# A change to a kernel

A Trainium2 kernel in raw Bass. Each change is traced through the code before it is run; then its result is given, and at the end why.

## The inputs

From the reference program:

~~~python
kernel_name = 'mk_conv_seq_d2_conv_nchw256_r2_78722a'
~~~

The reference program's inputs, by name, type and shape:

~~~text
x: float32 [16, 128, 32, 32]
L0_conv_ln1_g: float32 [128]
L0_conv_ln1_b: float32 [128]
L0_conv_qkv_w: float32 [384, 128]
L0_conv_qkv_b: float32 [384]
L0_conv_proj_w: float32 [128, 128]
L0_conv_proj_b: float32 [128]
L0_conv_rpb_table: float32 [225, 8]
L0_conv_ln2_g: float32 [128]
L0_conv_ln2_b: float32 [128]
L0_conv_w1: float32 [512, 128]
L0_conv_b1: float32 [512]
L0_conv_w2: float32 [128, 512]
L0_conv_b2: float32 [128]
L0_conv_rpi: int32 [64, 64]
L1_conv_in_w: float32 [128, 128, 1, 1]
L1_conv_in_b: float32 [128]
L1_conv_out_w: float32 [128, 128, 1, 1]
L1_conv_out_b: float32 [128]
L1_conv_dilh_w: float32 [128, 1, 1, 7]
L1_conv_dilv_w: float32 [128, 1, 7, 1]
L1_conv_pyr_w: float32 [4, 32, 4, 3, 3]
L1_conv_pyr_b: float32 [4, 32]
L1_conv_fuse_w: float32 [128, 1, 1, 1]
L1_conv_fuse_b: float32 [128]
L1_conv_dw11_w: float32 [128, 1, 1, 1]
L1_conv_dw11_b: float32 [128]
L1_conv_cr_w: float32 [3, 128, 1, 3, 3]
L1_conv_cr_b: float32 [3, 128]
L1_conv_batt_w1: float32 [16, 128, 1, 1]
L1_conv_batt_b1: float32 [16]
L1_conv_batt_w2: float32 [5, 16, 1, 1]
L1_conv_batt_b2: float32 [5]
L1_conv_conv_w: float32 [128, 128, 1, 1]
L1_conv_conv_b: float32 [128]
L1_conv_fac_w: float32 [128, 128, 1, 1]
L1_conv_fac_b: float32 [128]
L1_conv_fgm_w1: float32 [128, 128, 1, 1]
L1_conv_fgm_b1: float32 [128]
L1_conv_fgm_w2: float32 [128, 128, 1, 1]
L1_conv_fgm_b2: float32 [128]
L1_conv_fgm_alpha: float32 [128, 1, 1]
L1_conv_fgm_beta: float32 [128, 1, 1]
L1_conv_fgm_boost: float32 [128, 1, 1]
L1_conv_vis_w: float32 [1, 128, 3, 3]
L1_conv_vis_b: float32 [1]
L1_conv_base_weights: float32 [5]
~~~

## The kernel

This version passes the check below. Parts that the changes do not touch are left out, as marked.

~~~python
from contextlib import ExitStack
import numpy as np
import concourse.bass as bass
from concourse import mybir
F32 = mybir.dt.float32
I32 = mybir.dt.int32
ALU = mybir.AluOpType
ACT = mybir.ActivationFunctionType
AX = mybir.AxisListType
IMAGES, C, SIDE = 16, 128, 32
TOK = SIDE * SIDE
P = 128
CH = TOK // P
HALF = TOK // 2
WS, HEADS = 8, 8
WT = WS * WS
HD = C // HEADS
WIN = TOK // WT
PAIRS = WIN // 2
# ... lines 20 to 107 left out
def swin_conv_kernel(nc, x, cols, rows, mats, cons, rel_index, out):
    with ExitStack() as ctx:
# ... lines 110 to 138 left out
        rel_bias = sb("rel_bias", HEADS * WT)
        boost = sb("boost", CH, C)
        base = sb("base", ROUTES)
        dc_b2 = sb("dc_b2", P)
        tiny = sb("tiny", 8)
        x_in = sb("x_in", TOK)
        xw = sb("xw", TOK)
        attn_out = xw
        xT = sb("xT", CH, C)
        x1T = xT
        resT = sb("resT", CH, C)
        nT = sb("nT", CH, C)
        nC = sb("nC", TOK)
        qC, kC = sb("qC", TOK), sb("kC", TOK)
        k_heads = sb("k_heads", WIN, HEADS, WT)
        hidden = k_heads[:, 0:8].rearrange("p a h k -> p (a h k)").rearrange("p (f t) -> p f t", f=FC)
        v_pair = sb("v_pair", WIN, HP, 2, HD)
        score = sb("score", 2, HEADS, WT)
        prob = sb("prob", 2, HEADS * WT)
        probT = sb("probT", 2, HP, P)
# ... lines 159 to 165 stand in the diff
        hv, py = sb("hv", SIDE, SIDE), sb("py", SIDE, SIDE)
        xs = sb("xs", TOK)
        xe, xo = sb("xe", TOK), sb("xo", TOK)
        fft = sb("fft", 4, TOK)
        fa, fb, fc, fd = (fft[:, k] for k in range(4))
        relu = fb
        edge_half, edge = sb("edge_half", 256), sb("edge", SIDE, SIDE)
        axis_part = sb("axis_part", SIDE, SIDE)
        edge_cut = axis_part
        y_out = sb("y_out", TOK)
        sums = sb("sums", 4)
        vec = sb("vec", 16)
        batt_wide = sb("batt_wide", P)
        route = sb("route", 4, ROUTES)
        cr_scaled = sb("cr_scaled", 3, 9)
        cr_bias = sb("cr_bias", 3)
        mix = sb("mix", 8)
        bank = [ctx.enter_context(nc.psum_tensor(f"bank{i}", [P, HALF], F32)) for i in range(8)]
        loaded = sem("loaded")
        weights_raw_used = sem("weights_raw_used")
# ... lines 186 to 268 left out
        w_sb = sem("w_sb")
        r2_ps = sem("r2_ps")
        ge_sb = sem("ge_sb")
        go_sb = sem("go_sb")
# ... lines 273 to 290 left out
        hv_sb = sem("hv_sb")
        py_sb = sem("py_sb")
        part_sb = sem("part_sb")
        part_added = sem("part_added")
        gated_sb = sem("gated_sb")
        mixed_sb = sem("mixed_sb")
        relu_sb = sem("relu_sb")
        out_ps = sem("out_ps")
        out_sb = sem("out_sb")
        def grid(ap):
            return ap.rearrange("p (h w) -> p h w", w=SIDE)
        def natural_windows(ap, a):
            return ap.rearrange("p (a r b s) -> p a b r s", a=4, r=WS, b=4)[:, a]
        def windows(ap, a):
            return ap[:, 256 * a:256 * a + 256].rearrange("p (b r s) -> p b r s", b=4, r=WS)
        xs_hw = xs.rearrange("p (w h) -> p h w", w=SIDE)
        act_in = act[:, PAD:PAD + SIDE, PAD:PAD + SIDE]
        DVE_HEADS, ACT_HEADS = range(0, 5), range(5, HEADS)
        def head_mask(h):
            at = CONS["head_mask"][0] + h
# ... lines 311 to 317 stand in the diff
            sp.dma_start(cons_sb[:], cons).then_inc(loaded, 16)
            sp.dma_start(mats_sb[:], mats).then_inc(loaded, 16)
            sp.dma_start(cols_sb[:], cols).then_inc(loaded, 16)
            sp.dma_start(rows_sb[:], rows.broadcast_to([P, NROWS])).then_inc(loaded, 16)
            sp.dma_start(k_heads[:, 0:8].rearrange("p a h k -> p (a h k)").bitcast(I32),
                         rel_index.broadcast_to([P, WT * WT])).then_inc(loaded, 16)
            sp.dma_start(x_in[:], x[0]).then_inc(x_loaded, 16)
            def load(i):
                sp.wait_ge(xw_ready, i)
                sp.dma_start(x_in[:], x[i]).then_inc(x_loaded, 16)
            def store(n):
                sp.wait_ge(out_sb, 2 * n + 2)
                sp.dma_start(out[n], y_out[:]).then_inc(stored, 16)
            load(1)
            with sp.Fori(0, IMAGES - 2) as n:
                load(n + 2)
                store(n)
            store(IMAGES - 2)
            store(IMAGES - 1)
            sp.wait_ge(stored, 16 * IMAGES)
        @block.tensor
        def _(pe):
# ... lines 340 to 349 left out
            oh = [k_heads[:, 8:16].rearrange("p a h k -> p (a h k)"), fft[:].rearrange("p a t -> p (a t)")]
# ... lines 351 to 359 left out
            def turn4(dst, src, k):
                for c in range(4):
                    at = (4 * k + c) * P
                    last = pe.transpose(dst[:, c * P:(c + 1) * P], src[:, at:at + P], ident)
                return last
            def multiply4(dst, src, k, weights, first=None):
                for c in range(4):
                    at = (4 * k + c) * P
                    rhs = first if first is not None and at == 0 else weights
                    last = pe.matmul(dst[:, c * P:(c + 1) * P], src[:, at:at + P], rhs, start=True, stop=True)
# ... lines 370 to 381 left out
            def queries_keys(i):
                for k in range(2):
                    pe.wait_ge(xT_sb, 2 * i + k + 1)
                    pe.wait_ge(nC_sb, 2 * i + k + 1)
                    pe.matmul(bank[k][:], w_qkv[:, 0:C], nC[:, HALF * k:HALF * k + HALF],
                              start=True, stop=True).then_inc(q_ps, 1)
                for k in range(2):
                    pe.matmul(bank[2 + k][:], w_qkv[:, C:2 * C], nC[:, HALF * k:HALF * k + HALF],
                              start=True, stop=True).then_inc(k_ps, 1)
            def v(i):
                wv = w_qkv[:, 2 * C:3 * C].rearrange("p (g e d) -> p e g d", g=HP, e=2)
                for k in range(2):
                    pe.wait_ge(q_sb, 2 * i + k + 1)
                    for w in range(8):
                        t = nC[:, (8 * k + w) * WT:(8 * k + w + 1) * WT]
# ... lines 397 to 400 left out
            def scores(i, j):
# ... lines 402 to 409 left out
                for e in range(2):
                    w = 2 * j + e
                    last = pe.matmul(bank[2 + j % 2][64 * e:64 * e + 64, :], qC[:, w * WT:(w + 1) * WT],
                                     k_heads[:, w].rearrange("p h k -> p (h k)"), start=True, stop=True)
# ... lines 414 to 438 left out
            def n2_transposes(i, k):
                pe.wait_ge(n2T_sb, 2 * i + k + 1)
                pe.wait_ge(pT_sb, 8 * i + 8)
                pe.wait_ge(o_sb, 2 * i + 2)
                turn4(bank[k], nT_flat, k).then_inc(n2T_ps, 1)
            def mlp(i):
                def up(t):
                    k, f = divmod(t, FC)
                    b = (2, 3, 0, 1, 2, 3, 1, 2)[t]
                    if t < 2:
                        pe.wait_ge(x1_sb, 2 * i + t + 1)
                    elif t < 4:
                        pe.wait_ge(n2C_sb, 2 * i + t - 1)
                    else:
                        pe.wait_ge(up_sb, 8 * i + (1, 2, 4, 5)[t - 4])
                    pe.wait_ge(n2C_sb, 2 * i + k + 1)
                    pe.matmul(bank[b][:], w_up[:, f * P:(f + 1) * P], nC[:, HALF * k:HALF * k + HALF],
                              start=True, stop=True).then_inc(up_ps, 1)
                def down(k):
                    b = (0, 3)[k]
                    pe.wait_ge(up_sb, 8 * i + 4 + 4 * k)
                    for c in range(4):
                        pe.matmul(bank[b][:, c * P:(c + 1) * P], x1T[:, 4 * k + c], ident, is_transpose=True,
                                  start=(c == 0), stop=False)
                    for f in range(FC):
# ... lines 464 to 470 stand in the diff
                up(7)
                down(1)
            def in_conv(n):
                for k in range(2):
                    pe.wait_ge(xm_sb, 2 * n + k + 1)
                    pe.wait_ge(bo_sb, 2 * n)
                    pe.matmul(bank[4 + k][:], mat("in"), xm[:, HALF * k:HALF * k + HALF],
                              start=True, stop=True).then_inc(in_ps, 1)
            def tap(rows0, nrows, dil, t):
                y, x_ = rows0 + PAD + (t // 3 - 1) * dil, PAD + (t % 3 - 1) * dil
                return act[:, y:y + nrows, x_:x_ + SIDE]
            def edge_conv(n):
                pe.wait_ge(act_sb, 2 * n + 2)
                pe.wait_ge(out_sb, 2 * n)
                for t in range(9):
                    for q in range(4):
                        last = pe.matmul(bank[7][32 * q:32 * q + 32, 0:256], w_vis[:, t], tap(8 * q, 8, 1, t),
                                         start=(t == 0), stop=(t == 8))
                last.then_inc(edge_ps, 1)
            def gap_products(n):
# ... lines 491 to 509 left out
            def pyramid(n, k, taps):
                pe.wait_ge(act_sb, 2 * n + 2)
                for t in taps:
# ... lines 513 to 515 left out
                if taps[-1] == 8:
# ... lines 517 to 567 left out
            def last_even(n):
                for k in range(2):
                    pe.wait_ge(te_sb, 2 * n + k + 1)
                    multiply4(bank[6 + k], fc, k, con("idft_h")).then_inc(be_ps, 1)
            def last_odd(n):
                for k in range(2):
                    pe.wait_ge(to_sb, 2 * n + k + 1)
                    multiply4(bank[4 + k], fd, k, con("idft_h")).then_inc(bo_ps, 1)
            def out_conv(n):
                for k in range(2):
                    pe.wait_ge(relu_sb, n + 1)
                    pe.wait_ge(be_sb, 2 * n + k + 1)
                    pe.matmul(bank[6 + k][:], mat("out"), relu[:, HALF * k:HALF * k + HALF],
                              start=True, stop=True).then_inc(out_ps, 1)
            def conv_early(n, j):
                if j == 0:
                    pyramid(n, 1, range(0, 4))
                elif j == 1:
                    pyramid(n, 1, range(4, 9))
                elif j == 2:
                    dft_rows(n)
                elif j == 3:
# ... lines 590 to 601 stand in the diff
                elif j == 2:
# ... lines 603 to 612 stand in the diff
                queries_keys(i)
                v(i)
                scores(i, 0)
                scores(i, 1)
                for j in range(PAIRS):
                    prob_transposes(i, j)
                    if j + 2 < PAIRS:
                        scores(i, j + 2)
                    values(i, j)
# ... lines 622 to 628 stand in the diff
                x_transposes(i)
                edge_conv(n)
                gap_products(n)
                pyramid(n, 0, range(0, 3))
                n_transposes(i)
                mid_products(n)
                queries_keys(i)
                edge_spread(n)
                v(i)
                scores(i, 0)
                scores(i, 1)
                pyramid(n, 0, range(3, 9))
                for j in range(PAIRS):
                    if j == PAIRS - 1:
                        project(i, 0)
                    conv_early(n, j)
                    prob_transposes(i, j)
                    if j + 2 < PAIRS:
                        scores(i, j + 2)
                    conv_late(n, j)
                    values(i, j)
# ... lines 650 to 656 stand in the diff
                in_conv(n)
                edge_conv(n)
                gap_products(n)
                pyramid(n, 0, range(0, 9))
                mid_products(n)
                edge_spread(n)
                for j in range(PAIRS):
                    conv_early(n, j)
                    conv_late(n, j)
                last_odd(n)
                out_conv(n)
            swin_only(0)
            with pe.Fori(0, IMAGES - 1) as n:
                both(n, n + 1)
            conv_only(IMAGES - 1)
        @block.vector
        def _(dve):
            dve.memset(ones[:], 1.0)
            dve.memset(eps[:], LN_EPS)
            dve.memset(cut_bias[:], 1.3)
            dve.memset(y_out[:, P:2 * P], 0.0)
            dve.wait_ge(loaded, 16 * LOADS)
            index = k_heads[:, 0:8].rearrange("p a h k -> p (a h k)").bitcast(I32)
            oh = [k_heads[:, 8:16].rearrange("p a h k -> p (a h k)"), fft[:].rearrange("p a t -> p (a t)")]
# ... lines 681 to 685 left out
            dve.tensor_scalar(fuse_bias[:], col("pyr_b"), col("fuse_w"), col("fuse_b"), ALU.mult, ALU.add)
            dve.tensor_scalar(two_b1[:], row("fgm_b1"), 2.0, None, ALU.mult)
            dve.tensor_scalar(dc_b2[:], row("fgm_b2"), float(TOK), None, ALU.mult)
            for g in range(CH):
                at = CONS["high"][0] + g
                dve.tensor_scalar(boost[:, g], row("boost"), cons_sb[:, at:at + 1], 1.0, ALU.mult, ALU.add)
            dve.tensor_reduce(tiny[:, 0:1], row("base"), AX.X, ALU.max)
            dve.drain()
            dve.tensor_scalar(base[:], row("base"), tiny[:, 0:1], None, ALU.subtract).then_inc(setup_z, 1)
            dve.wait_ge(fold_ps, 1)
            scale = float(HD) ** -0.5
            dve.tensor_scalar(fold_b[:, 0:1], bank[0][:, 0:1], col("q_b"), scale, ALU.add, ALU.mult)
            dve.tensor_scalar(fold_b[:, 1:2], bank[0][:, 1:2], col("k_b"), None, ALU.add)
            dve.tensor_scalar(fold_b[:, 2:3], bank[0][:, 2:3], col("v_b"), None, ALU.add)
            dve.tensor_tensor(fold_b[:, 3:3 + FC], bank[0][:, 3:3 + FC],
                              cols_sb[:, COLS["b1"][0]:COLS["b1"][0] + FC], ALU.add)
            dve.drain()
            dve.tensor_scalar(y_out[:, 0:P], ones[:], fold_b[:, 2:3], None, ALU.mult)\
               .then_inc(v_wide_ready, 1)
            dve.tensor_scalar(w_qkv[:, 0:C], w_qkv[:, 0:C], col("ln1_g"), scale, ALU.mult, ALU.mult)
# ... lines 706 to 708 left out
            dve.tensor_reduce(tiny[:, 1:2], base[:], AX.X, ALU.add)
            dve.drain()
            dve.reciprocal(tiny[:, 2:3], tiny[:, 1:2])
            dve.drain()
            dve.tensor_scalar(base[:], base[:], tiny[:, 2:3], None, ALU.mult)
            dve.wait_ge(shift_ps, 1)
            dve.tensor_tensor(proj_shift[:], bank[1][:, 0:P], row("proj_b"), ALU.add)
            dve.wait_ge(rel_ps, 1)
            dve.tensor_copy(rel_bias[:], bank[2][:])
            dve.drain()
            dve.sem_inc(setup_dve, 1)
            def norm_stats(source, done, chunks=range(CH)):
                for c in chunks:
                    dve.bn_stats(stats[:, c], source(c))
                dve.drain()
# ... lines 724 to 726 left out
            def normalise(source, done, chunks=range(CH)):
                part = slice(chunks[0], chunks[-1] + 1)
                dve.reciprocal(rstd[:, part], std[:, part])
                dve.drain()
# ... lines 731 to 743 left out
            def keys(i):
                for k in range(2):
                    dve.wait_ge(k_ps, 2 * i + k + 1)
                    dve.wait_ge(kh_act, i)
                    dve.tensor_scalar(kC[:, HALF * k:HALF * k + HALF], bank[2 + k][:], fold_b[:, 1:2], None,
                                      ALU.add).then_inc(k_sb, 1)
            def key_heads(i):
                dve.drain()
                dve.wait_ge(down_ps, 2 * i)
                for h in DVE_HEADS:
                    last = dve.tensor_scalar(k_heads[:, :, h], kC.rearrange("p (w k) -> p w k", w=WIN),
                                             head_mask(h), None, ALU.mult)
                last.then_inc(kh_dve, 1)
            def bias_max(i, j):
# ... lines 758 to 760 left out
                dve.tensor_tensor(score[:, j % 2].rearrange("p h k -> p (h k)"), bank[2 + j % 2][:], rel_bias[:],
                                  ALU.add).then_inc(s_biased, 1)
                dve.drain()
                dve.tensor_reduce(row_max[:, j % 2], score[:, j % 2], AX.X, ALU.max).then_inc(s_max, 1)
            def row_sums(i, j):
                dve.wait_ge(s_exp, 8 * i + j + 1)
                dve.tensor_reduce(row_sum[:, j % 2], score[:, j % 2], AX.X, ALU.add)
                dve.drain()
                dve.reciprocal(row_inv[:, j % 2], row_sum[:, j % 2]).then_inc(s_inv, 1)
            def residual_stats(i, k):
                dve.wait_ge(proj_ps, 2 * i + k + 1)
                dve.wait_ge(res_sb, i + 1)
                dve.tensor_tensor(x1T[:, 4 * k:4 * k + 4].rearrange("p c d -> p (c d)"), bank[2 + k][:],
                                  resT[:, 4 * k:4 * k + 4].rearrange("p c d -> p (c d)"), ALU.add)\
                   .then_inc(x1_sb, 1)
                dve.drain()
# ... lines 777 to 780 left out
            def swin_out(i, k):
# ... lines 782 to 784 left out
                for a in range(2):
                    last = dve.tensor_scalar(natural_windows(xm[:], 2 * k + a), windows(bank[(0, 3)[k]][:], a),
                                             col("b2"), None, ALU.add)
                last.then_inc(xm_sb, 1)
            def gap(n):
                dve.wait_ge(act_sb, 2 * n + 2)
                dve.tensor_scalar(vec[:, 0:1], sums[:, 0:1], sums[:, 1:2], 1.0 / TOK, ALU.add, ALU.mult)\
                   .then_inc(gap_sb, 1)
            def attention_vectors(n):
                dve.wait_ge(gap_ps, n + 1)
                dve.wait_ge(abs_sb, n + 1)
                dve.tensor_scalar(vec[:, 1:2], bank[6][:, 0:1], col("fac_b"), None, ALU.add)
                dve.tensor_scalar(vec[0:BATT, 4:5], bank[6][0:BATT, 1:2], col("batt_b1")[0:BATT], 0.0,
                                  ALU.add, ALU.max)
                dve.drain()
                dve.tensor_scalar(vec[:, 2:3], vec[:, 1:2], -1.0, None, ALU.mult)
                dve.tensor_scalar(batt_wide[0:BATT], ones[0:BATT], vec[0:BATT, 4:5], None, ALU.mult)
                dve.drain()
                dve.tensor_tensor(vec[:, 3:4], vec[:, 1:2], vec[:, 2:3], ALU.max)
                dve.drain()
                dve.tensor_scalar(vec[:, 5:6], sums[:, 2:3], vec[:, 3:4], 1.0 / TOK, ALU.mult, ALU.mult)\
                   .then_inc(mid_sb, 1)
            def scaled_input(n):
                dve.wait_ge(mid_ps, n + 1)
                dve.tensor_tensor(route[:, 0], bank[6][:, 8:8 + ROUTES], row("batt_b2"), ALU.add)\
                   .then_inc(route_z, 1)
                dve.tensor_scalar(vec[:, 6:7], bank[6][:, 2:3], col("conv_b"), vec[:, 3:4], ALU.add, ALU.mult)
                dve.drain()
                dve.tensor_scalar(xs[:], xs[:], vec[:, 6:7], None, ALU.mult).then_inc(xs_sb, 1)
            def route_logits(n):
                dve.wait_ge(route_e, n + 1)
                dve.tensor_tensor(route[:, 2], route[:, 1], base[:], ALU.mult)
                dve.drain()
                dve.tensor_reduce(vec[:, 7:8], route[:, 2], AX.X, ALU.max)
                dve.drain()
                dve.tensor_scalar(route[:, 0], route[:, 2], vec[:, 7:8], None, ALU.subtract)\
                   .then_inc(route_d, 1)
            def route_weights(n):
                dve.wait_ge(route_f, n + 1)
                dve.tensor_reduce(vec[:, 8:9], route[:, 1], AX.X, ALU.add)
                dve.drain()
                dve.reciprocal(vec[:, 9:10], vec[:, 8:9])
                dve.drain()
                cw = route[:, 3]
                dve.tensor_scalar(cw, route[:, 1], vec[:, 9:10], None, ALU.mult)
                dve.drain()
                dve.wait_ge(py_sb, n)
                at = COLS["cr_w"][0]
                dve.tensor_tensor(cr_scaled[:], cols_sb[:, at:at + 27].rearrange("p (a t) -> p a t", a=3),
# ... lines 834 to 840 left out
                dve.drain()
                dve.tensor_tensor(mix[:, 4:5], cr_bias[:, 0:1], cr_bias[:, 1:2], ALU.add).then_inc(cw_sb, 1)
            def taps(n, which):
                for t in which:
                    a, k = divmod(t, 9)
                    src = (hor, ver)[a][:, k // 3:k // 3 + SIDE, k % 3:k % 3 + SIDE]
                    dve.drain()
                    if t == 9:
                        dve.wait_ge(axis_sb, 2 * n + 2)
                    if t == 0:
                        dve.wait_ge(axis_sb, 2 * n + 1)
                        dve.wait_ge(relu_sb, n)
                        last = dve.tensor_scalar(hv[:], src, cr_scaled[:, a, k:k + 1], mix[:, 4:5], ALU.mult, ALU.add)
                    else:
                        last = dve.scalar_tensor_tensor(hv[:], src, cr_scaled[:, a, k:k + 1], hv[:], ALU.mult,
                                                        ALU.add)
                    if t == 17:
                        last.then_inc(hv_sb, 1)
            def boosted(n):
                for k in range(2):
                    dve.wait_ge(w_ps, 2 * n + k + 1)
                    dve.wait_ge(t_ps, 2 * n + 2)
                    last = dve.tensor_tensor(fb[:, HALF * k:HALF * k + HALF], bank[6 + k][:],
                                             boost[:, 4 * k:4 * k + 4].rearrange("p g c -> p (g c)"), ALU.mult)
                last.then_inc(w_sb, 1)
                dve.drain()
                dve.tensor_tensor(fb[0:1, 0:C], fb[0:1, 0:C], dc_b2[0:1], ALU.add).then_inc(w_sb, 1)
            def odd_product(n):
                for k in range(2):
                    h = slice(HALF * k, HALF * k + HALF)
                    dve.wait_ge(r2_ps, 2 * n + k + 1)
                    dve.tensor_tensor(fd[:, h], bank[4 + k][:], fb[:, h], ALU.mult).then_inc(go_sb, 1)
            def mix_input(n):
                dve.wait_ge(abs_sb, n + 1)
                dve.scalar_tensor_tensor(grid(xm[:]), act_in, mix[:, 0:1], grid(xm[:]), ALU.mult, ALU.add)
                dve.drain()
                dve.scalar_tensor_tensor(grid(xm[:]), xs_hw, mix[:, 3:4], grid(xm[:]), ALU.mult, ALU.add)\
                   .then_inc(xm_mixed, 1)
            def mixture(n):
                dve.wait_ge(gated_sb, n + 1)
                dve.wait_ge(mag_sb, n + 1)
# ... lines 882 to 892 stand in the diff
                keys(i)
                key_heads(i)
                bias_max(i, 0)
                bias_max(i, 1)
                for j in range(PAIRS):
                    row_sums(i, j)
                    if j + 2 < PAIRS:
                        bias_max(i, j + 2)
                residual_stats(i, 0)
                norm2(i, 0)
                residual_stats(i, 1)
                norm2(i, 1)
                swin_out(i, 0)
                swin_out(i, 1)
            def both(n, i):
                gap(n)
                norm1_stats(i)
                attention_vectors(n)
                norm1(i)
                scaled_input(n)
                keys(i)
                key_heads(i)
                route_logits(n)
                route_weights(n)
                mix_input(n)
                taps(n, range(0, SLOT_TAPS[0]))
                bias_max(i, 0)
# ... lines 920 to 928 stand in the diff
                norm2(i, 1)
                taps(n, range(SLOT_TAPS[PAIRS], 18))
                swin_out(i, 0)
                mixture(n)
                swin_out(i, 1)
            def conv_only(n):
                gap(n)
                attention_vectors(n)
                scaled_input(n)
                route_logits(n)
                route_weights(n)
# ... lines 940 to 945 stand in the diff
            swin_only(0)
            with dve.Fori(0, IMAGES - 1) as n:
                both(n, n + 1)
            conv_only(IMAGES - 1)
        @block.scalar
        def _(act_):
            act_.wait_ge(setup_z, 1)
            act_.activation(base[:], base[:], ACT.Exp).then_inc(setup_exp, 1)
            act_.wait_ge(setup_dve, 1)
            act_.wait_ge(zeroed, 1)
            def to_windows(i):
                act_.wait_ge(x_loaded, 16 * i + 16)
                act_.wait_ge(proj_ps, 2 * i)
                for a in range(4):
                    last = act_.activation(windows(xw[:], a), natural_windows(x_in[:], a), ACT.Copy)
                last.then_inc(xw_ready, 1)
            def x_copy(i):
                for k in range(2):
                    act_.wait_ge(xT_ps, 2 * i + k + 1)
                    act_.wait_ge(down_ps, 2 * i)
                    act_.activation(xT[:, 4 * k:4 * k + 4].rearrange("p c d -> p (c d)"), bank[k][:], ACT.Copy)\
                        .then_inc(xT_sb, 1)
            def deviation1(i):
                act_.wait_ge(ln1_var, i + 1)
                act_.activation(std[:], mv[:, :, 1], ACT.Sqrt, bias=eps[:]).then_inc(ln1_std, 1)
            def deviation2(i, k):
                act_.wait_ge(ln2_var, 2 * i + k + 1)
                act_.activation(std[:, 4 * k:4 * k + 4], mv[:, 4 * k:4 * k + 4, 1], ACT.Sqrt, bias=eps[:])\
                    .then_inc(ln2_std, 1)
            def copy(dst, src):
                return act_.activation(dst, src, ACT.Copy)
            def half(ap, k):
                return ap[:, HALF * k:HALF * k + HALF]
            def n_copy(i):
                for k in range(2):
                    act_.wait_ge(nT_ps, 2 * i + k + 1)
                    copy(half(nC, k), bank[2 + k][:]).then_inc(nC_sb, 1)
            def n2_copy(i, k):
                act_.wait_ge(n2T_ps, 2 * i + k + 1)
                act_.wait_ge(py_sb, i)
                copy(half(nC, k), bank[k][:]).then_inc(n2C_sb, 1)
            def queries(i):
                for k in range(2):
                    act_.wait_ge(q_ps, 2 * i + k + 1)
                    act_.activation(qC[:, HALF * k:HALF * k + HALF], bank[k][:], ACT.Identity, bias=fold_b[:, 0:1])\
                        .then_inc(q_sb, 1)
            def key_heads(i):
                act_.wait_ge(k_sb, 2 * i + 2)
                act_.wait_ge(down_ps, 2 * i)
                for h in ACT_HEADS:
                    last = act_.activation(k_heads[:, :, h], kC.rearrange("p (w k) -> p w k", w=WIN), ACT.Copy,
                                           scale=head_mask(h))
                last.then_inc(kh_act, 1)
            def v_copy(i):
                for k in range(2):
                    act_.wait_ge(v_ps, 2 * i + k + 1)
                    for e in range(2):
                        dst = v_pair[64 * e:64 * e + 64, 8 * k:8 * k + 8, :, e].rearrange("p w g d -> p (w g) d")
                        src = bank[k][64 * e:64 * e + 64, :].rearrange("p (w d) -> p w d", d=HD)
                        last = act_.activation(dst, src, ACT.Copy)
                    last.then_inc(v_sb, 1)
            def exponent(i, j):
                act_.wait_ge(s_sub, 8 * i + j + 1)
                act_.activation(score[:, j % 2].rearrange("p h k -> p (h k)"),
                                score[:, j % 2].rearrange("p h k -> p (h k)"), ACT.Exp).then_inc(s_exp, 1)
            def prob_copy(i, j):
                act_.wait_ge(pT_ps, 8 * i + j + 1)
                act_.activation(probT[:, j % 2].rearrange("p g t -> p (g t)"), bank[0][:], ACT.Copy)\
                    .then_inc(pT_sb, 1)
            def attention_copy(i, k):
                act_.wait_ge(o_ps, 8 * i + 4 * k + 4)
                act_.activation(attn_out[:, HALF * k:HALF * k + HALF], bank[1][:], ACT.Copy).then_inc(o_sb, 1)
# ... lines 1018 to 1030 left out
            def magnitudes(n):
                act_.drain()
# ... lines 1033 to 1047 left out
                    act_.wait_ge(gated_sb, n)
                    act_.activation(edge[:, 16 * k:16 * k + 16], bank[6 + k].rearrange("p (h w) -> p h w", w=SIDE),
                                    ACT.Identity, bias=ones[:, 0:1]).then_inc(edge_sb, 1)
            def edge_cuts(n):
                act_.drain()
                act_.wait_ge(axis_sb, 2 * n + 2)
                act_.activation(edge_cut[:], edge[:], ACT.Identity, bias=cut_bias[:], scale=-0.3).then_inc(cut_sb, 1)
            def pyr_copy(n, k):
                act_.wait_ge(pyr_ps, 2 * n + k + 1)
                act_.wait_ge(py_sb, n)
                act_.activation(pyr[:, 1 + 16 * k:17 + 16 * k, 1:1 + SIDE],
                                bank[4 + k].rearrange("p (h w) -> p h w", w=SIDE), ACT.Identity, bias=fuse_bias[:],
                                scale=col("fuse_w")).then_inc(pyr_sb, 1)
            def pyr_tap(n, k):
                src = pyr[:, k // 3:k // 3 + SIDE, k % 3:k % 3 + SIDE]
                if k == 0:
                    act_.drain()
                    act_.wait_ge(gated_sb, n)
                    act_.wait_ge(cw_sb, n + 1)
                    act_.activation(py[:], src, ACT.Identity, bias=cr_bias[:, 2:3], scale=cr_scaled[:, 2, 0:1])\
                        .then_inc(part_sb, 1)
# ... lines 1069 to 1075 stand in the diff
            def rows_of(ps):
                return ps.rearrange("c (b a) -> c b a", a=SIDE)
            def square(dst, ps, k):
                to = dst.rearrange("c (h j w) -> c j h w", j=CH, w=4)[:, 4 * k:4 * k + 4]
                return act_.activation(to, ps.rearrange("c (j h w) -> c j h w", j=4, w=4), ACT.Square)
            def x2_copy(n):
                for k in range(2):
                    act_.wait_ge(x2_ps, 2 * n + k + 1)
                    copy(half(fa, k), bank[6 + k][:]).then_inc(x2_sb, 1)
            def row_spectrum_copy(n):
                for k in range(2):
                    act_.wait_ge(h_ps, 2 * n + k + 1)
                    copy(other_order(fb, k), rows_of(bank[4 + k])).then_inc(h_sb, 1)
            def spectrum_turn_copy(n):
                for k in range(2):
                    act_.wait_ge(t_ps, 2 * n + k + 1)
                    copy(half(fa, k), bank[6 + k][:]).then_inc(t_sb, 1)
            def r_even_copy(n):
                for k in range(2):
                    act_.wait_ge(r1_ps, 2 * n + k + 1)
# ... lines 1096 to 1113 left out
            def square_even(n):
                for k in range(2):
                    act_.wait_ge(be_ps, 2 * n + k + 1)
                    square(fa, bank[6 + k], k).then_inc(be_sb, 1)
            def square_odd(n):
                for k in range(2):
                    act_.wait_ge(bo_ps, 2 * n + k + 1)
                    square(fb, bank[4 + k], k).then_inc(bo_sb, 1)
            def magnitude(n):
                act_.wait_ge(sq_sb, n + 1)
                act_.activation(fa, fa, ACT.Sqrt).then_inc(mag_sb, 1)
            def rectify(n):
                act_.wait_ge(mixed_sb, n + 1)
                act_.activation(grid(relu), hv[:], ACT.Relu, bias=mix[:, 1:2]).then_inc(relu_sb, 1)
            def out_copy(n):
                for k in range(2):
                    act_.wait_ge(out_ps, 2 * n + k + 1)
                    act_.wait_ge(stored, 16 * n)
                    act_.activation(y_out[:, HALF * k:HALF * k + HALF], bank[6 + k][:], ACT.Identity,
                                    bias=col("out_b")).then_inc(out_sb, 1)
            def conv_early(n, j):
                if j == 0:
                    pyr_copy(n, 0)
                elif j == 2:
# ... lines 1138 to 1149 stand in the diff
                    x2_copy(n)
                elif j == 2:
# ... lines 1152 to 1161 stand in the diff
            def swin_only(i):
                to_windows(i)
                x_copy(i)
                deviation1(i)
                n_copy(i)
                queries(i)
                key_heads(i)
                v_copy(i)
                exponent(i, 0)
                exponent(i, 1)
                for j in range(PAIRS):
                    prob_copy(i, j)
                    if j + 2 < PAIRS:
                        exponent(i, j + 2)
                    if j == 4:
                        attention_copy(i, 0)
                deviation2(i, 0)
                attention_copy(i, 1)
                n2_copy(i, 0)
                deviation2(i, 1)
                n2_copy(i, 1)
                mlp_gelu(i)
            def both(n, i):
# ... lines 1185 to 1190 left out
                edge_sigmoid(n)
                route_sigmoid(n)
                queries(i)
                key_heads(i)
                route_exponent(n)
                v_copy(i)
                edge_copy(n)
                exponent(i, 0)
                exponent(i, 1)
                for j in range(PAIRS):
                    conv_early(n, j)
                    prob_copy(i, j)
                    if j == 4:
                        attention_copy(i, 0)
                    conv_late(n, j)
                    if j + 2 < PAIRS:
                        exponent(i, j + 2)
                    pyr_taps(n, j)
                deviation2(i, 0)
                attention_copy(i, 1)
# ... lines 1211 to 1216 stand in the diff
                rectify(n)
                out_copy(n)
            def conv_only(n):
                in_gelu(n)
                magnitudes(n)
                edge_sigmoid(n)
                route_sigmoid(n)
                route_exponent(n)
                edge_copy(n)
                for j in range(PAIRS):
# ... lines 1227 to 1232 stand in the diff
                out_copy(n)
            swin_only(0)
            with act_.Fori(0, IMAGES - 1) as n:
                both(n, n + 1)
            conv_only(IMAGES - 1)
        @block.gpsimd
        def _(pool):
            pool.memset(act[:], 0.0)
            for padded in (hor, ver, pyr):
                pool.memset(padded[:], 0.0)
            pool.memset(v_pair[:], 0.0)
            pool.drain()
            pool.sem_inc(zeroed, 1)
            pool.wait_ge(setup_dve, 1)
            def residual_in(i):
                pool.wait_ge(xT_sb, 2 * i + 2)
                pool.sem_inc(pool_turns)
                pool.wait_ge(x1_sb, 2 * i)
                pool.sem_inc(pool_turns)
                pool.tensor_tensor(resT[:], xT[:], proj_shift[:].unsqueeze(1).broadcast_to([P, CH, C]), ALU.add)\
                    .then_inc(res_sb, 1)
            def less_max(i, j):
                pool.wait_ge(s_max, 8 * i + j + 1)
                pool.sem_inc(pool_turns)
                pool.tensor_tensor(score[:, j % 2], score[:, j % 2],
                                   row_max[:, j % 2].unsqueeze(2).broadcast_to([P, HEADS, WT]), ALU.subtract)\
                    .then_inc(s_sub, 1)
# ... lines 1260 to 1271 left out
            def axis_conv(n, a, offsets):
                dst, name = ((hor, "dilh"), (ver, "dilv"))[a]
                body = dst[:, 1:1 + SIDE, 1:1 + SIDE]
                for off in offsets:
# ... lines 1276 to 1290 left out
                    pool.drain()
                    pool.tensor_scalar(axis_part[part], of, weight, 1.0, ALU.mult, ALU.mult)
                    pool.drain()
                    last = pool.tensor_tensor(body[part], body[part], axis_part[part], ALU.add)
# ... lines 1295 to 1305 left out
                                   two[:, :, 31:16:-1].unsqueeze(3).broadcast_to([P, 2, 15, 2]), op)
                return pool.tensor_tensor(d[:, 0, :, 0:2], two[:, :, 0:17:16], two[:, :, 0:17:16], op)
            def even_odd(n):
                pool.wait_ge(xs_sb, n + 1)
                pool.sem_inc(pool_turns)
                pool.wait_ge(r2_ps, 2 * n)
                pool.sem_inc(pool_turns)
                mirrored(xe[:], ALU.add).then_inc(xe_sb, 1)
                mirrored(xo[:], ALU.subtract).then_inc(xo_sb, 1)
            def even_bias(n):
                pool.wait_ge(r1_sb, 2 * n + 2)
                pool.sem_inc(pool_turns)
                f = fc.rearrange("p (g c) -> p g c", g=CH)
                pool.tensor_tensor(f, f, two_b1[:].unsqueeze(1).broadcast_to([P, CH, C]), ALU.add)
            def even_product(n):
                pool.wait_ge(w_sb, 2 * n + 2)
                pool.sem_inc(pool_turns)
                pool.drain()
                pool.tensor_tensor(fc, fc, fb, ALU.mult).then_inc(ge_sb, 1)
            def add_part(n, k):
# ... lines 1326 to 1332 stand in the diff
            def gate_pyramid(n):
                pool.wait_ge(cut_sb, n + 1)
                pool.sem_inc(pool_turns)
                pool.wait_ge(xm_mixed, n + 1)
                pool.sem_inc(pool_turns)
                pool.tensor_tensor(py[:], py[:], edge_cut[:], ALU.mult)
                pool.drain()
                pool.tensor_tensor(py[:], py[:], grid(xm[:]), ALU.add).then_inc(pyramid_gated, 1)
            def gate_axes(n):
                pool.wait_ge(hv_sb, n + 1)
                pool.sem_inc(pool_turns)
                pool.wait_ge(edge_sb, 2 * n + 2)
                pool.sem_inc(pool_turns)
                pool.tensor_tensor(hv[:], hv[:], edge[:], ALU.mult)
                pool.drain()
                pool.tensor_tensor(hv[:], hv[:], py[:], ALU.add).then_inc(gated_sb, 1)
            def square_sum(n):
                pool.wait_ge(be_sb, 2 * n + 2)
                pool.sem_inc(pool_turns)
                pool.wait_ge(bo_sb, 2 * n + 2)
                pool.sem_inc(pool_turns)
                pool.tensor_tensor(fa, fa, fb, ALU.add).then_inc(sq_sb, 1)
            def swin_only(i):
                residual_in(i)
                less_max(i, 0)
                less_max(i, 1)
                for j in range(PAIRS):
                    normalise(i, j)
                    if j + 2 < PAIRS:
                        less_max(i, j + 2)
            def both(n, i):
                residual_in(i)
                axis_conv(n, 0, OFFSETS)
                even_odd(n)
                axis_conv(n, 1, OFFSETS[:2])
                less_max(i, 0)
# ... lines 1369 to 1385 stand in the diff
            def conv_only(n):
                axis_conv(n, 0, OFFSETS)
                even_odd(n)
                axis_conv(n, 1, OFFSETS)
                add_part(n, 1)
                add_part(n, 2)
                even_bias(n)
                even_product(n)
                for k in range(3, 9):
                    add_part(n, k)
                gate_pyramid(n)
                square_sum(n)
                gate_axes(n)
            swin_only(0)
            with pool.Fori(0, IMAGES - 1) as n:
                both(n, n + 1)
            conv_only(IMAGES - 1)
def kernel(**inputs):
    import concourse.bacc as bacc
    from concourse.bass_utils import run_bass_kernel_spmd
# ... lines 1406 to 1448 left out
    arrays = {
        "x_dram": np.ascontiguousarray(a["x"].reshape(IMAGES, C, TOK)),
# ... lines 1451 to 1459 left out
    args.append(nc.dram_tensor("out_dram", (IMAGES, C, TOK), F32, kind="ExternalOutput").ap())
# ... lines 1461 to 1464 left out
~~~

## The check

Each version is built for the chip and then run in the instruction-level simulator with its race detector on. The run must end, and the outputs must be finite and agree with the reference within bounds. A version can fail by a data race, a semaphore race, a deadlock, NaN or inf, wrong values, a read of memory that it has not written, or a refusal by the build. The simulator fills memory that was never written with NaN and refuses most reads of bytes that still belong to an earlier tile.

## Change 1, to the kernel above

~~~diff
--- before.py
+++ after.py
@@ -159,7 +159,8 @@
         stats, mv = sb("stats", CH, 6), sb("mv", CH, 2)
         std, rstd = sb("std", CH), sb("rstd", CH)
         row_max, row_sum, row_inv = sb("row_max", 2, HEADS), sb("row_sum", 2, HEADS), sb("row_inv", 2, HEADS)
-        parts = (kC, nC)
+        parts = (kC, nC, kC, nC, kC, k_heads[:, 14:16].rearrange("p w h k -> p (w h k)"), kC,
+                 k_heads[:, 14:16].rearrange("p w h k -> p (w h k)"), kC)
         xm = sb("xm", TOK)
         act = sb("act", SP, SP)
         hor, ver, pyr = sb("hor", S1, S1), sb("ver", S1, S1), sb("pyr", S1, S1)
@@ -311,7 +312,7 @@
             return cons_sb[:, at:at + 1]
         block = ctx.enter_context(nc.Block())
         LOADS = 5
-        PYR_TAPS = (0, 0, 2, 3, 4, 6, 7, 8, 9)
+        PYR_TAPS = (0, 0, 2, 3, 3, 4, 5, 5, 6, 9)
         SLOT_TAPS = (1, 2, 4, 6, 7, 8, 9, 10, 11)
         @block.sync
         def _(sp):
@@ -464,7 +465,10 @@
                         last = pe.matmul(bank[b][:], w_down[:, f * P:(f + 1) * P],
                                          hidden[:, f, HALF * k:HALF * k + HALF], start=False, stop=(f == FC - 1))
                     last.then_inc(down_ps, 1)
-                for t in range(6):
+                for t in range(3):
+                    up(t)
+                n2_transposes(i, 1)
+                for t in range(3, 6):
                     up(t)
                 down(0)
                 up(6)
@@ -590,12 +594,10 @@
                     r_even(n)
                 elif j == 4:
                     r_odd(n)
-                elif j == 5:
+                elif j == 6:
                     inverse_odd(n)
-                elif j == 6:
+                elif j == 7:
                     turn_odd(n)
-                elif j == 7:
-                    last_even(n)
             def conv_late(n, j):
                 if j == 1:
                     x2_conv(n)
@@ -603,10 +605,12 @@
                     turn_spectrum(n)
                 elif j == 3:
                     dft_columns(n)
-                elif j == 4:
+                elif j == 5:
                     inverse_even(n)
-                elif j == 5:
+                elif j == 6:
                     turn_even(n)
+                elif j == 7:
+                    last_even(n)
             def swin_only(i):
                 x_transposes(i)
                 n_transposes(i)
@@ -622,7 +626,6 @@
                 project(i, 0)
                 project(i, 1)
                 n2_transposes(i, 0)
-                n2_transposes(i, 1)
                 mlp(i)
             def both(n, i):
                 in_conv(n)
@@ -650,7 +653,6 @@
                 last_odd(n)
                 project(i, 1)
                 n2_transposes(i, 0)
-                n2_transposes(i, 1)
                 mlp(i)
                 out_conv(n)
             def conv_only(n):
@@ -882,11 +884,10 @@
                 dve.scalar_tensor_tensor(hv[:], grid(fa), mix[:, 2:3], hv[:], ALU.mult, ALU.add)\
                    .then_inc(mixed_sb, 1)
             def conv_slot(n, j):
-                taps(n, range(SLOT_TAPS[j], SLOT_TAPS[j + 1]))
-                if j == 3:
+                if j == 4:
                     boosted(n)
-                if j == 4:
                     odd_product(n)
+                taps(n, range(SLOT_TAPS[j] + 1, SLOT_TAPS[j + 1]))
             def swin_only(i):
                 norm1_stats(i)
                 norm1(i)
@@ -920,9 +921,10 @@
                 bias_max(i, 1)
                 for j in range(PAIRS):
                     row_sums(i, j)
-                    conv_slot(n, j)
+                    taps(n, range(SLOT_TAPS[j], SLOT_TAPS[j] + 1))
                     if j + 2 < PAIRS:
                         bias_max(i, j + 2)
+                    conv_slot(n, j)
                 residual_stats(i, 0)
                 norm2(i, 0)
                 residual_stats(i, 1)
@@ -940,6 +942,7 @@
                 mix_input(n)
                 taps(n, range(0, SLOT_TAPS[0]))
                 for j in range(PAIRS):
+                    taps(n, range(SLOT_TAPS[j], SLOT_TAPS[j] + 1))
                     conv_slot(n, j)
                 taps(n, range(SLOT_TAPS[PAIRS], 18))
                 mixture(n)
@@ -1069,7 +1072,7 @@
                     return
                 if k > 2:
                     act_.wait_ge(part_added, 8 * n + k - 2)
-                act_.activation(grid(parts[k % 2]), src, ACT.Copy, scale=cr_scaled[:, 2, k:k + 1])\
+                act_.activation(grid(parts[k][:, 0:TOK]), src, ACT.Copy, scale=cr_scaled[:, 2, k:k + 1])\
                     .then_inc(part_sb, 1)
             def other_order(dst, k):
                 return dst.rearrange("c (a b) -> c b a", b=SIDE)[:, 16 * k:16 * k + 16]
@@ -1138,12 +1141,10 @@
                     row_spectrum_copy(n)
                 elif j == 3:
                     r_even_copy(n)
-                elif j == 5:
+                elif j == 6:
                     inverse_odd_copy(n)
-                elif j == 6:
+                elif j == 7:
                     turn_odd_copy(n)
-                elif j == 7:
-                    square_even(n)
             def conv_late(n, j):
                 if j == 1:
                     pyr_copy(n, 1)
@@ -1152,10 +1153,12 @@
                     spectrum_turn_copy(n)
                 elif j == 3:
                     edge_cuts(n)
-                elif j == 4:
+                elif j == 5:
                     inverse_even_copy(n)
-                elif j == 5:
+                elif j == 6:
                     turn_even_copy(n)
+                elif j == 7:
+                    square_even(n)
             def pyr_taps(n, j):
                 for k in range(PYR_TAPS[j], PYR_TAPS[j + 1]):
                     pyr_tap(n, k)
@@ -1211,6 +1214,7 @@
                 n2_copy(i, 0)
                 square_odd(n)
                 deviation2(i, 1)
+                pyr_taps(n, PAIRS)
                 n2_copy(i, 1)
                 magnitude(n)
                 mlp_gelu(i)
@@ -1227,6 +1231,7 @@
                     conv_early(n, j)
                     conv_late(n, j)
                     pyr_taps(n, j)
+                pyr_taps(n, PAIRS)
                 square_odd(n)
                 magnitude(n)
                 rectify(n)
@@ -1326,7 +1331,7 @@
                 pool.drain()
                 pool.wait_ge(part_sb, 9 * n + k + 1)
                 pool.sem_inc(pool_turns)
-                pool.tensor_tensor(py[:], py[:], grid(parts[k % 2]), ALU.add).then_inc(part_added, 1)
+                pool.tensor_tensor(py[:], py[:], grid(parts[k][:, 0:TOK]), ALU.add).then_inc(part_added, 1)
                 if k == 8:
                     pool.drain()
                     pool.sem_inc(py_sb, 1)
@@ -1369,17 +1374,17 @@
                 less_max(i, 1)
                 for j in range(PAIRS):
                     normalise(i, j)
+                    if j + 2 < PAIRS:
+                        less_max(i, j + 2)
                     if j < 3:
                         axis_conv(n, 1, OFFSETS[2 + j:3 + j])
                     elif j == 4:
                         even_bias(n)
                         even_product(n)
-                    if j + 2 < PAIRS:
-                        less_max(i, j + 2)
-                    if j > 1:
-                        add_part(n, j - 1)
-                add_part(n, 7)
-                add_part(n, 8)
+                    else:
+                        add_part(n, (1, 0, 2, 3, 4)[j - 3])
+                for k in range(5, 9):
+                    add_part(n, k)
                 gate_pyramid(n)
                 square_sum(n)
                 gate_axes(n)
~~~

### Trace

1. Hunks in order.
 - `parts`: nine entries; taps 5 and 7 use `k_heads[:, 14:16]`, tap 3 `nC`, taps 2, 4, 6, 8 `kC`.
 - `PYR_TAPS`: ten entries, ending 5, 5, 6, 9.
 - PE `mlp`: `n2_transposes(i, 1)` (bank 1) moves between `up(2)` and `up(3)`; removed from `swin_only` and `both`.
 - PE `conv_early`/`conv_late`: inverse_odd to 6, turn_odd to 7, inverse_even to 5, turn_even to 6, `last_even` to late 7.
 - DVE `conv_slot`: boosted and odd_product both at j=4; one tap is split off, before `bias_max` in `both` and before `conv_slot` in `conv_only`.
 - ACT `pyr_tap`: writes `parts[k][:, 0:TOK]`.
 - ACT `conv_early`/`conv_late`: the same slot moves as PE.
 - ACT `both`: `pyr_taps(n, PAIRS)` between `deviation2(i, 1)` and `n2_copy(i, 1)`; in `conv_only`, after the pair loop.
 - Pool `add_part`: reads `parts[k][:, 0:TOK]`.
 - Pool `both`: `less_max` earlier, add_part 1 to 4 at j = 3, 5, 6, 7, then 5 to 8 after the loop.

2. Shape of the new part. `k_heads` is `[WIN=16, HEADS=8, WT=64]`, so two windows hold 2·8·64 = 1024 = TOK elements. `hidden` uses windows 0 to 7, which is disjoint. The slice `[:, 0:TOK]` covers the whole view, and `grid` makes it 32 by 32. These are SBUF operands for ScalarE and GpSimd, with no PSUM operand on Pool. Legal.

3. Which taps go where? `PYR_TAPS = (0,0,2,3,3,4,5,5,6,9)`. j=0: none. j=1: 0, 1. j=2: 2. j=3: none. j=4: 3. j=5: 4. j=6: none. j=7: 5. Index 8 (`PAIRS`): range(6, 9), so taps 6, 7, 8. Index 9 exists. All nine taps occur once.

4. Can tap 5 overwrite windows 14 and 15 while scores still read them? `scores(i, 7)` reads w = 14, 15 and is issued at PE j=5. Tap 5 comes on ACT after `prob_copy(i, 7)`, which waits `pT_ps` ≥ 8i+8. Those transposes follow scores 7 on PE, and the Trainium skill's TensorE page has matmuls complete in program order. Ordered.

5. Buffer reuse between taps: `act_.wait_ge(part_added, 8 * n + k - 2)`, with adds counted k = 1 to 8. Tap 3 (`nC`) waits for add 1, the earlier `nC` reader. Tap 4 (`kC`) waits for add 2; tap 6 for add 4; tap 7 (`k_heads`) for add 5; tap 8 for add 6. Each wait names the previous reader of its buffer, so reuse is covered. The next image's `key_heads` writes on DVE follow `mixture(n)`, which waits `gated_sb`; that comes after Pool's add 8. On ACT they follow `rectify`, which waits `mixed_sb`. Covered.

6. MLP order. `up(0)`, `up(1)`, `up(2)` use banks 2, 3, 0, with k=0, and need `n2C_sb` ≥ 2i+1, supplied by `n2_copy(i, 0)`. `n2_transposes(i, 1)` then writes bank 1 after `o_sb` ≥ 2i+2, by which time the attention copy has read bank 1. `up(3)` in bank 1 waits `n2C_sb` ≥ 2i+2. `swin_only(0)` on ACT does `n2_copy(0, 0)`, `deviation2(0, 1)`, `n2_copy(0, 1)`; each `n2_copy` waits `py_sb` ≥ 0, met at once. Image 0's attention part goes through.

7. Pool and ACT in the pair loop of `both(0, 1)`. Pool j=3 does add 1 (tap 1 issued at ACT j=1); j=4 even_bias and even_product, needing `w_sb` from DVE's boosted at slot 4; j=5, 6, 7 adds 2, 3, 4. ACT tap 3 at j=4 needs add 1 at Pool j=3; tap 4 at j=5 needs add 2 at Pool j=5, after `less_max(i, 7)`, whose dependent `exponent(i, 7)` is earlier on ACT than tap 4. Tap 5 at j=7 needs add 3 at Pool j=6. `inverse_even_copy` at late 5 follows PE's inverse_even at late 5, itself after Pool j=4. No cycle appears inside the loop in the printed lines; several bodies such as inverse_even are left out.

8. What does the tail of ACT `both` do? Its order after the loop is `deviation2(i, 0)`, `attention_copy(i, 1)`, then `n2_copy(i, 0)`, `square_odd(n)`, `deviation2(i, 1)`, `pyr_taps(n, PAIRS)`, `n2_copy(i, 1)`. The unchanged body of n2_copy has
 `act_.wait_ge(py_sb, i)`
 before `copy(half(nC, k), bank[k][:])`. The question is whether `py_sb` can reach i before taps 6 to 8 are issued.

9. `py_sb` is raised in `add_part` by `if k == 8: pool.drain(); pool.sem_inc(py_sb, 1)`, once per convolved image. The other printed waits, `dve.wait_ge(py_sb, n)` and `act_.wait_ge(py_sb, n)` in pyr_copy, agree with that count: n images done before image n. For n=0, i=1: `py_sb` starts at 0, as `swin_only(0)` on Pool calls no add_part, and `n2_copy(1, 0)` needs 1.

10. Follow it. The increment needs `add_part(0, 8)`, which waits `part_sb` ≥ 9·0+8+1 = 9. Through j=7 ACT has issued taps 0 to 5, so `part_sb` reaches 6. Pool does adds 1 to 5, then `add_part(0, 6)` waits `part_sb` ≥ 7. Tap 6 sits behind `n2_copy(1, 0)` on ACT, whose instruction queue the skill's TensorE page calls strict FIFO. ACT waits for `py_sb` = 1; Pool waits for `part_sb` = 7. Neither can move, and no other engine's printed code raises either semaphore.

11. Did the old code avoid it? The old `PYR_TAPS` ended at 9 for index 8, so taps 0 to 8 were all issued inside the loop before n2_copy. The diff moves three taps past the wait and leaves that wait as it was. In `conv_only` there is no n2_copy, so that path is unaffected but is never reached.

12. Remaining places, briefly. boosted and odd_product at slot 4 keep their `w_ps`, `t_ps` and `r2_ps` waits. `square_even` still waits `be_ps`, with `last_even` ahead of `last_odd` on PE. No printed line shows an unordered access earlier in the run.

13. Weighing: the wait in step 10 is unsatisfiable on every schedule, in the first trip of the combined loop. Nothing before it shows a certain fault. The forecast is a hang: ScalarE held at `py_sb` ≥ 1, GpSimd at `part_sb` ≥ 7.

Verdict before the run: it deadlocks (chance of passing: 3 in 100).

### Result

The version failed with a data race.

~~~text
RaceCondition: Single-core race (core 0)
READ(fft) without proper synchronization with prior op WRITE(fft) which is DVE instruction #221, but this READ is only synchronized with DVE instructions through #220.
Prior Instruction I-1899 : DVE TensorTensor out=[dt.float32@fft_set+1024:[[4096, 1], [1, 128]]] in=[dt.float32@fft_set+1024:[[4096, 1], [1, 128]], dt.float32@dc_b2_set:[[128, 1], [1, 128]]] op=AluOpType.add  update:S[w_sb]++1
Current Instruction I-1901 : DVE TensorTensor wait:S[r2_ps]>=R[DVE_tmp_1804] out=[dt.float32@fft_set+3072:[[4096, 128], [1, 512]]] in=[dt.float32@bank4_set:[[512, 128], [1, 512]], dt.float32@fft_set+1024:[[4096, 128], [1, 512]]] op=AluOpType.mult  update:S[go_sb]++1
~~~

## Trying a fix

The message names DVE TensorTensor I-1899, `boosted`'s addition of `dc_b2` at `fft_set+1024`, which is `fb`; I-1901, `odd_product`'s first multiply, reads that range. It is synchronized with DVE only through #220; the writer is #221. The change made the calls adjacent at `j == 4`. Previously a tap's `dve.drain()` separated them; waiting for `r2_ps` does not cover #221. A drain between the calls serves both loops.

Step 10's deadlock is still ahead: `n2_copy(1, 0)` waits for `py_sb` 1 before ACT issues taps 6 to 8. That wait guarded `nC` as a part. Now only adds 1 and 3 read `nC`, and tap 5 at `j=7` already waits for `part_added` of `8 * n + 3`. The `py_sb` wait in `n2_copy` must go; the guard stands.

~~~diff
--- before.py
+++ after.py
@@ -887,4 +887,5 @@
                 if j == 4:
                     boosted(n)
+                    dve.drain()
                     odd_product(n)
                 taps(n, range(SLOT_TAPS[j] + 1, SLOT_TAPS[j + 1]))
@@ -986,5 +987,4 @@
             def n2_copy(i, k):
                 act_.wait_ge(n2T_ps, 2 * i + k + 1)
-                act_.wait_ge(py_sb, i)
                 copy(half(nC, k), bank[k][:]).then_inc(n2C_sb, 1)
             def queries(i):
~~~

The drain finishes the addition into `fb` before the multiply reads it. Without the circular wait, ACT reaches taps 6 to 8, so Pool can finish add 8 and raise `py_sb`. The later overwrite of `nC` follows add 3 through tap 5's wait, and `swin_only(0)` has no earlier parts. The main risk is another hazard in the moved slots or the new `k_heads` buffer that involves a left-out body; the printed orders favour a pass. Chance of passing: 80 in 100.

The patched version passed the check.

The run confirms that the two edits together pass; neither was tested alone, and the patched version was not run on a chip. They cure both faults and keep the change's slots; the add and the first multiply no longer overlap. "The `py_sb` wait in `n2_copy` must go" is too strong: by the printed lines it could stay if `pyr_taps(n, PAIRS)` came before `n2_copy(i, 0)`, which gives up part of the new placement; that order was not run.

## Why change 1 failed

The message sets the rule, and the Trainium skill's VectorE page supports it: a read-after-write on one engine needs ordering, and the PSUM page makes a drain a completion point. Before the change, the drains of `bias_max(i, 5)` and `row_sums(i, 4)` also protected these lines in `both`. The VectorE page measured stale reads of a writer's tail; this read starts at column 0 of `fb`, so what a chip returns is unclear.

The trace in hindsight. Step 12 went wrong. It passed `boosted` and `odd_product` at slot 4 because they keep their `w_ps`, `t_ps` and `r2_ps` waits, as if waits on TensorE also ordered VectorE against itself. The printed taps could not help: at j=4, `range(SLOT_TAPS[j] + 1, SLOT_TAPS[j + 1])` is range(8, 8), empty, and it comes after the pair in any case. Reading the last line of `boosted` beside the first multiply of `odd_product` would have shown the overlap. Step 13's claim that nothing before the tail shows a certain fault falls with it.

The circular wait of steps 8 to 10 follows from the printed code, but the race at slot 4 stopped the run first, so the hang itself was never seen. The patched version lacks that wait and ran to the end.

To carry over. When a change takes a `drain` out from between two instructions of one engine, look for a read-after-write: compare each write before the gap that no remaining drain or wait completes with each read after it, up to the next drain. A wait on another engine's semaphore does not order that pair unless its increment depends on the write.
